# Down-projection weight preparation moved into the attention tail, with raw weights staged in dead weight slots, and a pipelined final combine

A Trainium2 kernel in raw Bass, reviewed for correctness before it was run.

## The reference

~~~python
import numpy as np
import jax
import jax.numpy as jnp
def _softmax(x, axis=-1):
    return jax.nn.softmax(x, axis=axis)
def _gelu(x):
    return jax.nn.gelu(x, approximate=True)
def _silu(x):
    return jax.nn.silu(x)
def _sigmoid(x):
    return jax.nn.sigmoid(x)
def _layernorm(x, axis=-1, eps=1e-05):
    m = jnp.mean(x, axis=axis, keepdims=True)
    v = jnp.var(x, axis=axis, keepdims=True)
    return (x - m) / jnp.sqrt(v + eps)
def _scatter_add(tgt, idx, src, axis=0):
    return tgt.at[idx].add(src)
def _segment_sum(src, seg, n):
    return jax.ops.segment_sum(src, seg, n)
kernel_name = 'mk_recurrent_d1_jaxref_r8_437048'
def setup_inputs(seed: int=0):
    np.random.seed(seed)
    _w = jnp.asarray
    def _L0_attn_setup():
        import jax, jax.numpy as jnp
        import numpy as np
        import math
        H = 16
        KV = 8
        D = 128
        HID = 256
        LAYER_IDX = 1
        LAMBDA_INIT = 0.8 - 0.6 * math.exp(-0.3 * LAYER_IDX)
        EPS = 1e-05
        key = jax.random.key(seed)
        ks = jax.random.split(key, 8)
        B, S = (2, 256)
        op_size = H * D + 2 * KV * D
        return {'hidden_states': jax.random.normal(ks[0], (B, S, HID), jnp.float32), 'Wqkv_w': jax.random.normal(ks[1], (op_size, HID), jnp.float32) * 0.02, 'Wqkv_b': jnp.zeros((op_size,), jnp.float32), 'lambda_q1': jax.random.normal(ks[2], (D,), jnp.float32) * 0.1, 'lambda_k1': jax.random.normal(ks[3], (D,), jnp.float32) * 0.1, 'lambda_q2': jax.random.normal(ks[4], (D,), jnp.float32) * 0.1, 'lambda_k2': jax.random.normal(ks[5], (D,), jnp.float32) * 0.1, 'subln_w': jnp.ones((2 * D,), jnp.float32), 'out_w': jax.random.normal(ks[6], (HID, H * D), jnp.float32) * 0.02, 'out_b': jnp.zeros((HID,), jnp.float32)}
    _L0_attn_in = _L0_attn_setup()
    def _L0_ffn_setup():
        import jax, jax.numpy as jnp
        import numpy as np
        HIDDEN = 256
        FFN = 704
        N_EXPERTS = 8
        TOP_K = 2
        BATCH, SEQ = (2, 256)
        key = jax.random.key(seed)
        ks = jax.random.split(key, 6)
        s_in = 1.0 / np.sqrt(HIDDEN)
        s_ffn = 1.0 / np.sqrt(FFN)
        return {'hidden_states': jax.random.normal(ks[0], (BATCH, SEQ, HIDDEN), jnp.float32), 'gate_w': jax.random.normal(ks[1], (N_EXPERTS, HIDDEN), jnp.float32) * s_in, 'w_in_gate': jax.random.normal(ks[2], (N_EXPERTS, FFN, HIDDEN), jnp.float32) * s_in, 'w_in_up': jax.random.normal(ks[3], (N_EXPERTS, FFN, HIDDEN), jnp.float32) * s_in, 'w_out': jax.random.normal(ks[4], (N_EXPERTS, HIDDEN, FFN), jnp.float32) * s_ffn, 'bias': jax.random.normal(ks[5], (HIDDEN,), jnp.float32) * 0.02}
    _L0_ffn_in = _L0_ffn_setup()
    _d = {'L0_attn_hidden_states': _L0_attn_in['hidden_states'], 'L0_attn_Wqkv_w': _L0_attn_in['Wqkv_w'], 'L0_attn_Wqkv_b': _L0_attn_in['Wqkv_b'], 'L0_attn_lambda_q1': _L0_attn_in['lambda_q1'], 'L0_attn_lambda_k1': _L0_attn_in['lambda_k1'], 'L0_attn_lambda_q2': _L0_attn_in['lambda_q2'], 'L0_attn_lambda_k2': _L0_attn_in['lambda_k2'], 'L0_attn_subln_w': _L0_attn_in['subln_w'], 'L0_attn_out_w': _L0_attn_in['out_w'], 'L0_attn_out_b': _L0_attn_in['out_b'], 'L0_ffn_gate_w': _L0_ffn_in['gate_w'], 'L0_ffn_w_in_gate': _L0_ffn_in['w_in_gate'], 'L0_ffn_w_in_up': _L0_ffn_in['w_in_up'], 'L0_ffn_w_out': _L0_ffn_in['w_out'], 'L0_ffn_bias': _L0_ffn_in['bias']}
    _x0 = _d['L0_attn_hidden_states']
    _d['L0_attn_hidden_states'] = jax.random.normal(jax.random.fold_in(jax.random.key(seed), 1), (8, 256, 256), dtype=_x0.dtype)
    del _x0
    return _d
def reference(L0_attn_hidden_states, L0_attn_Wqkv_w, L0_attn_Wqkv_b, L0_attn_lambda_q1, L0_attn_lambda_k1, L0_attn_lambda_q2, L0_attn_lambda_k2, L0_attn_subln_w, L0_attn_out_w, L0_attn_out_b, L0_ffn_gate_w, L0_ffn_w_in_gate, L0_ffn_w_in_up, L0_ffn_w_out, L0_ffn_bias):
    def _L0_attn_ref(hidden_states, Wqkv_w, Wqkv_b, lambda_q1, lambda_k1, lambda_q2, lambda_k2, subln_w, out_w, out_b):
        import jax, jax.numpy as jnp
        import numpy as np
        import math
        H = 16
        KV = 8
        D = 128
        HID = 256
        LAYER_IDX = 1
        LAMBDA_INIT = 0.8 - 0.6 * math.exp(-0.3 * LAYER_IDX)
        EPS = 1e-05
        B, S, _ = hidden_states.shape
        qkv = hidden_states @ Wqkv_w.T + Wqkv_b
        q, k, v = jnp.split(qkv, [H * D, H * D + KV * D], axis=-1)
        q = q.reshape(B, S, H // 2, 2, D)
        k = k.reshape(B, S, KV // 2, 2, D)
        v = v.reshape(B, S, KV // 2, 2 * D)
        rep = H // KV
        k = jnp.repeat(k, rep, axis=2)
        v = jnp.repeat(v, rep, axis=2)
        scale = D ** (-0.5)
        causal = jnp.tril(jnp.ones((S, S), bool))
        neg = jnp.finfo(jnp.float32).min
        def attn_map(qi, ki):
            s = jnp.einsum('bqhd,bkhd->bhqk', qi, ki) * scale
            s = jnp.where(causal, s, neg)
            return jax.nn.softmax(s, axis=-1)
        p1 = attn_map(q[:, :, :, 0], k[:, :, :, 0])
        p2 = attn_map(q[:, :, :, 1], k[:, :, :, 1])
        lam1 = jnp.exp(jnp.sum(lambda_q1 * lambda_k1))
        lam2 = jnp.exp(jnp.sum(lambda_q2 * lambda_k2))
        lam = lam1 - lam2 + LAMBDA_INIT
        p = p1 - lam * p2
        o = jnp.einsum('bhqk,bkhe->bqhe', p, v)
        rms = jax.lax.rsqrt(jnp.mean(o * o, axis=-1, keepdims=True) + EPS)
        o = o * rms * subln_w
        o = o * (1.0 - LAMBDA_INIT)
        o = o.reshape(B, S, H * D)
        return o @ out_w.T + out_b
    def _L0_ffn_ref(hidden_states, gate_w, w_in_gate, w_in_up, w_out, bias):
        import jax, jax.numpy as jnp
        import numpy as np
        HIDDEN = 256
        FFN = 704
        N_EXPERTS = 8
        TOP_K = 2
        BATCH, SEQ = (2, 256)
        B, S, D = hidden_states.shape
        x = hidden_states.reshape(-1, D)
        T = x.shape[0]
        logits = jnp.einsum('td,ed->te', x, gate_w)
        top_vals, top_idx = jax.lax.top_k(logits, TOP_K)
        top_w = jax.nn.softmax(top_vals, axis=-1)
        routes = jnp.zeros((T, N_EXPERTS), dtype=x.dtype)
        routes = routes.at[jnp.arange(T)[:, None], top_idx].set(top_w)
        out = jnp.zeros_like(x)
        for e in range(N_EXPERTS):
            g = jnp.einsum('td,fd->tf', x, w_in_gate[e])
            u = jnp.einsum('td,fd->tf', x, w_in_up[e])
            h = jax.nn.silu(g) * u
            y = jnp.einsum('tf,df->td', h, w_out[e])
            out = out + routes[:, e, None] * y
        out = out + bias
        return out.reshape(B, S, D)
    x = L0_attn_hidden_states
    xn = _layernorm(x, axis=-1)
    s = _L0_attn_ref(xn, L0_attn_Wqkv_w, L0_attn_Wqkv_b, L0_attn_lambda_q1, L0_attn_lambda_k1, L0_attn_lambda_q2, L0_attn_lambda_k2, L0_attn_subln_w, L0_attn_out_w, L0_attn_out_b)
    g = _silu(_L0_ffn_ref(xn, L0_ffn_gate_w, L0_ffn_w_in_gate, L0_ffn_w_in_up, L0_ffn_w_out, L0_ffn_bias))
    x = x + s * g
    return x
_drawn_inputs = setup_inputs
def setup_inputs(seed=0):
    import zlib
    import numpy as np
    out = dict(_drawn_inputs(seed))
    spreads = {'L0_attn_Wqkv_b': (0.0, 0.1),
     'L0_attn_subln_w': (1.0, 0.59),
     'L0_attn_out_b': (0.0, 0.362)}
    factors = {'L0_attn_lambda_q1': 8.0,
     'L0_attn_lambda_k1': 64.0,
     'L0_attn_lambda_q2': 64.0,
     'L0_attn_lambda_k2': 8.0,
     'L0_ffn_bias': 8.0}
    for name, (base, spread) in spreads.items():
        noise = np.random.default_rng([zlib.crc32(name.encode()), seed]).standard_normal(out[name].shape)
        drawn = base * np.exp(spread * noise) if base else spread * noise
        out[name] = jnp.asarray(drawn.astype(out[name].dtype))
    for name, factor in factors.items():
        out[name] = (out[name] * factor).astype(out[name].dtype)
    return out
~~~

## The kernel before

This version passed the check below.

Parts that the change does not touch are left out, as marked.

~~~python
import math
from contextlib import ExitStack
import concourse.bass as bass
from concourse import mybir
F32 = mybir.dt.float32
F16 = mybir.dt.float16
I32 = mybir.dt.int32
U32 = mybir.dt.uint32
ALU = mybir.AluOpType
ACT = mybir.ActivationFunctionType
AX = mybir.AxisListType.X
ds = bass.ds
P = 128
B, S, D = 8, 256, 256
T = B * S
NT = T // P
DK = D // P
NH = 8
HD = 128
VD = 256
NG = 4
NU = B * NG
NN = B * NH
NE = 8
FF = 704
FB = -(-FF // P)
H0 = [min(c * P, FF - P) for c in range(FB)]
GUW = 2 * FF
EB = 3
NS = 2 * T // P + NE - 1
NQ = NS // 4 + 1
SLOTS = NS * P
NPAD = (SLOTS - 2 * T) // P
XG = 4
XT = NT // XG
WGC = 4096 // NG
ROW = 516
LAMBDA_INIT = 0.8 - 0.6 * math.exp(-0.3)
EPS = 1e-5
WS = 64.0
ES = 32.0
HS = 16.0
SCALE = HD ** -0.5 / (WS * WS)
MASK = 65504.0
def build(nc, x, wqkv, qkb, vb, lam_in, sub, wo, outb, gw, wgu, wd, fbias, out):
    xrow_dram = nc.dram_tensor("xrow_dram", (SLOTS, ROW // 2), F32, kind="Internal").ap()
    y_dram = nc.dram_tensor("y_dram", (2 * T + NPAD * P, D), F32, kind="Internal").ap()
    xT_dram = nc.dram_tensor("xT_dram", (B * P, 4 * S), F16, kind="Internal").ap()
    s_dram = nc.dram_tensor("s_dram", (T, D), F32, kind="Internal").ap()
    with ExitStack() as ctx:
        def sb(name, shape, dt):
            return ctx.enter_context(nc.sbuf_tensor(name, shape, dt))
        def sem(name):
            return ctx.enter_context(nc.semaphore(name))
        GU = sb("GU", [P, NE, DK, 2, GUW], F16)
        gu32 = GU[:, :, :, :, :].rearrange("p e k h n -> p (e k h n)").bitcast(F32)
        EXP32 = DK * GUW
        WQ = gu32[:, 0:8192].rearrange("p (k n) -> p k n", k=DK)
        X0 = gu32[:, 3 * EXP32:3 * EXP32 + NT * D].rearrange("p (t d) -> p t d", t=NT)
        XR0 = 3 * EXP32 + NT * D
        XROW = gu32[:, XR0:XR0 + NT * 2 * ROW // 2].rearrange("p (t k w) -> p t k w", t=NT, k=2)
        XROWH = XROW.bitcast(F16)
        WO3 = gu32[:, XR0 + NT * ROW:XR0 + NT * ROW + 1024]
        PADR = gu32[:, 5632:5632 + NPAD * ROW // 2].rearrange("p (k w) -> p k w", k=NPAD)
        FX = gu32[:, 0:4096].rearrange("p (t d) -> p t d", t=NT)
        FSA = gu32[:, 4096:8192].rearrange("p (t d) -> p t d", t=NT)
        FY = gu32[:, 8192:16384].rearrange("p (k t d) -> p k t d", k=2, t=NT)
        W2 = sb("W2", [P, 24576], F16)
        wqh = W2[:, 0:8192].rearrange("p (k n) -> p k n", k=DK)
        wql = W2[:, 8192:16384].rearrange("p (k n) -> p k n", k=DK)
        woh = W2[:, 16384:20480].rearrange("p (t n) -> p t n", t=16)
        wol = W2[:, 20480:24576].rearrange("p (t n) -> p t n", t=16)
        WD = W2[:, :].rearrange("p (e h b n) -> p e h b n", e=NE, h=2, b=FB)
        stage = sb("stage", [P, 2, 1536], F32)
        stg = stage[:, :, :].rearrange("p a n -> p (a n)")
        WOC = [stg[:, 0:1024], stg[:, 1024:2048], stg[:, 2048:3072], WO3]
        WK = sb("WK", [P, 11264], F32)
        at = [0]
        def view(words, dt=F32):
            v = WK[:, at[0]:at[0] + words]
            at[0] += words
            assert at[0] <= 11264
            return v if dt == F32 else v.bitcast(dt)
        xT2 = WK[:, 11264 - 7 * 512:11264].bitcast(F16).rearrange("p (b k h t) -> p b k h t", b=B - 1, k=DK, h=2)
        rt = X0.rearrange("p t d -> p (t d)")
        at[0] = 0
        xT = view(512, F16).rearrange("p (k h t) -> p k h t", k=DK, h=2)
        qh = view(1024, F16).rearrange("p (u m t) -> p u m t", u=2, m=4)
        ql = view(1024, F16).rearrange("p (u m t) -> p u m t", u=2, m=4)
        kh = view(512, F16).rearrange("p (u m t) -> p u m t", u=2, m=2)
        kl = view(512, F16).rearrange("p (u m t) -> p u m t", u=2, m=2)
# ... lines 92 to 103 left out
        at[0] = 0
        xg = view(4 * ROW // 2).rearrange("p (b w) -> p b w", b=4)
        xgh = xg.bitcast(F16)
        xgT = view(512, F16).rearrange("p (b n) -> p b n", b=2)
        sg = view(2 * 768).rearrange("p (b n) -> p b n", b=2)
        h32 = view(2 * 768).rearrange("p (b n) -> p b n", b=2)
        hh = view(768, F16).rearrange("p (b n) -> p b n", b=2)
        hl = view(768, F16).rearrange("p (b n) -> p b n", b=2)
        yy = view(1024).rearrange("p (b n) -> p b n", b=4)
        ident16 = sb("ident16", [P, P], F16)
        ident32 = sb("ident32", [P, P], F32)
        maskl = sb("maskl", [P, P], F16)
        maskr = sb("maskr", [P, P], F16)
        sut = sb("sut", [P, P], F16)
        ones16 = sb("ones16", [P, P], F16)
        es_c = sb("es_c", [P, 1], F32)
        half_c = sb("half_c", [P, NT // 2], F32)
        ki = sb("ki", [P, NPAD], I32)
        kf = sb("kf", [P, NPAD], F32)
# ... lines 123 to 160 left out
        L = rview(NT, NE)
# ... lines 162 to 200 left out
        PS = ctx.enter_context(nc.psum_tensor("PS", [P, 8, 512], F32))
        PSH = [PS[:, i, :].bitcast(F16) for i in range(8)]
        bPJ = [PS[:, 0, :], PS[:, 1, :]]
        bS = PS[:, 2:4, :]
        GUP = PS[:, 0:6, :].rearrange("p (a b) n -> p a (b n)", a=2)
# ... lines 206 to 270 left out
        s_oT = sem("s_oT")
        s_oThi = sem("s_oThi")
        s_oTlo = sem("s_oTlo")
        s_heads_out = sem("s_heads_out")
        s_so_ready = sem("s_so_ready")
        s_s_out = sem("s_s_out")
        s_gu_in = [sem(f"s_gu_in{i}") for i in range(2)]
        s_gu_mul = sem("s_gu_mul")
        s_gu_split = sem("s_gu_split")
        s_wd_in = [sem(f"s_wd_in{i}") for i in range(2)]
        s_wdhi = sem("s_wdhi")
        s_wdlo = sem("s_wdlo")
        s_xg_in = [sem(f"s_xg_in{i}") for i in range(4)]
        s_xgTp = sem("s_xgTp")
        s_xgT_ready = sem("s_xgT_ready")
        s_gup = sem("s_gup")
        s_silu = sem("s_silu")
        s_hmul = sem("s_hmul")
        s_hTp = sem("s_hTp")
        s_hhi = sem("s_hhi")
        s_hlo = sem("s_hlo")
        s_yp = sem("s_yp")
        s_yev = sem("s_yev")
        s_y_out = [sem(f"s_y_out{i}") for i in range(4)]
        s_scatter_turn = sem("s_scatter_turn")
        s_fin_in = sem("s_fin_in")
        s_fin_sum = sem("s_fin_sum")
        s_fin_add = sem("s_fin_add")
        s_fin_mul = sem("s_fin_mul")
        s_fin_silu = sem("s_fin_silu")
        s_fin_done = sem("s_fin_done")
        s_fin_out = sem("s_fin_out")
        def pos(value):
            return not isinstance(value, int) or value > 0
        block = ctx.enter_context(nc.Block())
# ... lines 306 to 317 left out
        def ahead(b, j):
            u = b * NG + (j + 2) // 2
            return u, (j + 2) // 2 % NG, (j + 2) // 2 % 2
        def tiles(eng, step):
            for j in range(4):
                step(0, j)
# ... lines 324 to 329 left out
        def _(eng):
# ... lines 331 to 344 left out
            def load_gu(e, k):
                if pos(e * 8 + k * 4 - 4):
                    eng.wait_ge(s_gu_split, e * 8 + k * 4 - 4)
                src = wgu[ds(e, 1), :, k, :].rearrange("a p n -> (a p) n")
                eng.dma_start(stage[:, k, 0:GUW], src).then_inc(s_gu_in[k], 16)
            def store_s(b):
                eng.wait_ge(s_so_ready, b + 1)
                eng.dma_start(s_dram[ds(b * S, S), :].rearrange("(q p) d -> p q d", p=P),
                              so.rearrange("p (q d) -> p q d", q=2)).then_inc(s_s_out, 16)
            eng.wait_ge(s_wohi, 4)
            eng.wait_ge(s_wolo, 4)
# ... lines 356 to 359 left out
            with eng.Fori(1, B - 1) as b:
                if pos(b * 16):
                    eng.wait_ge(s_proj, b * 16)
                load_xT(b)
                load_gu(b, 1)
                store_s(b - 1)
                load_gu(b + 1, 0)
            eng.wait_ge(s_proj, (B - 1) * 16)
            load_xT(B - 1)
            load_gu(B - 1, 1)
            store_s(B - 2)
            store_s(B - 1)
            eng.wait_ge(s_s_out, 16 * B)
            eng.wait_ge(s_gu_split, 8 * NE)
            for e in range(NE):
                if e >= 2:
                    if pos(e - 1):
                        eng.wait_ge(s_wdhi, e - 1)
                    if pos(e - 1):
                        eng.wait_ge(s_wdlo, e - 1)
                st = stage[:, e % 2, :].rearrange("p (b n) -> p b n", b=FB)
                eng.dma_start(st, wd[e]).then_inc(s_wd_in[e % 2], 16)
            def load(t, j):
                if isinstance(t, int) and 4 * t + j >= NS:
                    return
                if pos(t * 16):
                    eng.wait_ge(s_y_out[j], t * 16)
                eng.dma_start(xg[:, j, :], xrow_dram[ds(t * (4 * P) + j * P, P), :]).then_inc(s_xg_in[j], 16)
            eng.wait_ge(s_scat_out, 16 * (2 * NT + NPAD))
            tiles(eng, load)
            for j in range(4):
                eng.wait_ge(s_y_out[j], 16 * ((NS + 3 - j) // 4))
            eng.dma_start(FX, x.rearrange("(t p) d -> p t d", p=P)).then_inc(s_fin_in, 16)
            eng.dma_start(FSA, s_dram.rearrange("(t p) d -> p t d", p=P)).then_inc(s_fin_in, 16)
            for k in range(2):
                eng.dma_start(FY[:, k, :, :], y_dram[k * T:k * T + T, :].rearrange("(t p) d -> p t d", p=P)).then_inc(s_fin_in, 16)
            for q in range(4):
                eng.wait_ge(s_fin_done, 2 * q + 2)
                eng.dma_start(out[q * 512:q * 512 + 512, :].rearrange("(t p) d -> p t d", p=P), FX[:, 4 * q:4 * q + 4, :]).then_inc(s_fin_out, 16)
            eng.wait_ge(s_fin_out, 64)
        @block.gpsimd
        def _(eng):
            eng.memset(ident16[:, :], 0.0).then_inc(s_consts, 1)
            eng.memset(ident32[:, :], 0.0).then_inc(s_consts, 1)
            eng.memset(maskl[:, :], 0.0).then_inc(s_consts, 1)
            eng.memset(maskr[:, :], 0.0).then_inc(s_consts, 1)
            eng.memset(sut[:, :], 1.0).then_inc(s_consts, 1)
            eng.wait_ge(s_consts, 5)
            for m, v in ((ident16, 1.0), (ident32, 1.0), (maskl, MASK)):
# ... lines 409 to 414 left out
            eng.memset(ones16[:, :], 1.0).then_inc(s_consts, 1)
            eng.memset(es_c[:, :], ES).then_inc(s_consts, 1)
            eng.memset(half_c[:, :], -0.5).then_inc(s_consts, 1)
            eng.iota(ki[:, :], pattern=[[P, NPAD]], base=0, channel_multiplier=1).then_inc(s_consts, 1)
            eng.iota(revi[:, :], pattern=[[-1, NE]], base=NE, channel_multiplier=0).then_inc(s_consts, 1)
            eng.iota(ti[:, :], pattern=[[1, NS]], base=0, channel_multiplier=0).then_inc(s_consts, 1)
            eng.wait_ge(s_consts, 16)
            eng.tensor_copy(rev[:, :], revi[:, :]).then_inc(s_kf_ready, 1)
# ... lines 423 to 435 left out
            def wo_lo(c):
                t = slice(4 * c, 4 * c + 4)
                eng.wait_ge(s_wohi, c + 1)
                eng.tensor_tensor(wol[:, t, :].rearrange("p a n -> p (a n)"), WOC[c],
                                  woh[:, t, :].rearrange("p a n -> p (a n)"), ALU.subtract).then_inc(s_wolo, 1)
            def dispatch(t):
                for k in range(2):
# ... lines 443 to 453 left out
            def value_lo(b, j):
# ... lines 455 to 458 left out
                eng.tensor_tensor(vl[:, up, :, :].rearrange("p t n -> p (t n)"), v32,
                                  vh[:, up, :, :].rearrange("p t n -> p (t n)"), ALU.subtract).then_inc(s_vlo_ready, 1)
            def split(b, j):
                if j >= NH:
# ... lines 463 to 470 left out
                if isinstance(b, int) and b == 0 and j == 0:
                    eng.wait_ge(s_wqlo, NG)
                eng.tensor_tensor(hi, w, sc, ALU.mult).then_inc(s_gu_mul, 1)
                eng.tensor_tensor(w, w, sc, ALU.mult).then_inc(s_gu_mul, 1)
                eng.wait_ge(s_gu_mul, b * 16 + (2 * j + 2))
                eng.tensor_tensor(lo, w, hi, ALU.subtract).then_inc(s_gu_split, 1)
            def root(b, j, lag):
                n, par = b * NH + j, (j + lag) % 2
# ... lines 479 to 493 left out
                elif j == NH // 2 and not isinstance(b, int):
                    eng.wait_ge(s_scat_out, 16 * (2 * NT + NPAD))
            value_lo(0, -1)
            for c in range(4):
                wo_lo(c)
            eng.wait_ge(s_slots_ready, 1)
            eng.wait_ge(s_fields, 3)
            eng.wait_ge(s_copied, 1)
            steps(eng, step)
            def scatter(t, j):
                i = t * 4 + j
                if isinstance(i, int) and i == 0:
                    return
                if pos(i):
                    eng.wait_ge(s_yev, i)
                eng.sem_inc(s_scatter_turn, 1)
                q = (j + 3) % 4
                eng.indirect_dma_start(y_dram, bass.IndirectOffsetOnAxis(ap=xg[:, q, 256:257].bitcast(U32), axis=0),
                                       yy[:, q, :], None).then_inc(s_y_out[q], 16)
            tiles(eng, scatter)
            for j in range(4):
                eng.wait_ge(s_y_out[j], 16 * ((NS + 3 - j) // 4))
        def three(o, ah, al_, bh, bl, first, last, **kw):
            nc.tensor.matmul(o, ah, bh, start=first, stop=False, **kw)
# ... lines 518 to 520 left out
        def _(eng):
# ... lines 522 to 541 left out
            def proj(b, j, i):
# ... lines 543 to 554 left out
                elif pos(u * 3 + (i + 1 if j % 2 else 0)):
                    eng.wait_ge(s_projhi, u * 3 + (i + 1 if j % 2 else 0))
                    eng.wait_ge(s_projlo, u * 3 + (i + 1 if j % 2 else 0))
                if j % 2 == 1 and i == 1:
                    vc = slice(g * WGC + 768, g * WGC + 768 + VD)
# ... lines 560 to 564 left out
                else:
                    c0 = g * WGC + (i * 256 if j % 2 == 0 else 512)
                    for m in range(2):
                        c = c0 + m * P
                        for k in range(DK):
                            l = three(bank[:, m * S:m * S + S], wqh[:, k, c:c + P], wql[:, k, c:c + P],
                                      xT[:, k, 0, :], xT[:, k, 1, :], k == 0, k == DK - 1)
                l.then_inc(s_proj, 1)
            def score(b, j):
                n = b * NH + j
# ... lines 575 to 672 left out
            def tile(t, j):
# ... lines 674 to 698 left out
                if not isinstance(i, int) or i < NS:
                    gate_up(1)
                    gate_up(2).then_inc(s_gup, 1)
                    if not isinstance(i, int) or i + 1 < NS:
                        xt(t, j + 1)
                if not isinstance(i, int) or i >= 1:
                    if pos(i):
                        eng.wait_ge(s_hhi, i)
                        eng.wait_ge(s_hlo, i)
                    if pos(i - 1):
                        eng.wait_ge(s_yev, i - 1)
                    for c in range(FB):
                        w = [WD[:, ds(e1, 1), h, c, :].rearrange("p a n -> p (a n)") for h in range(2)]
                        l = three(PS[:, 6, 0:D], hh[:, last, c * P:c * P + P], hl[:, last, c * P:c * P + P], w[0], w[1], c == 0, c == FB - 1)
                    l.then_inc(s_yp, 1)
            eng.wait_ge(s_gu_split, 8 * NE)
            eng.wait_ge(s_texp_ready, 1)
            eng.wait_ge(s_so_ready, B)
            xt(0, 0)
            eng.wait_ge(s_wdhi, NE)
            eng.wait_ge(s_wdlo, NE)
            tiles(eng, tile)
        @block.scalar
        def _(eng):
            act = eng.activation
            eng.dma_start(lam_s[:, :, :].rearrange("p a b -> p (a b)"), lam_in.partition_broadcast(P)).then_inc(s_small_in, 16)
            eng.dma_start(gw_s[:, :, :], gw).then_inc(s_small_in, 16)
            eng.dma_start(qkb_s[:, :], qkb).then_inc(s_small_in, 16)
            eng.dma_start(sub_s[:, :], sub).then_inc(s_small_in, 16)
            eng.wait_ge(s_small_in, 16 * 4)
            act(gwh[:, :, :], gw_s[:, :, :], ACT.Copy, scale=WS).then_inc(s_gw_ready, 1)
            act(qkb64[:, :], qkb_s[:, :], ACT.Copy, scale=WS).then_inc(s_lam_ready, 1)
            eng.dma_start(vb_s[:, :, :].rearrange("p a b -> p (a b)"), vb.partition_broadcast(P)).then_inc(s_bias_in, 16)
            eng.dma_start(ob_s[:, :], outb.partition_broadcast(P)).then_inc(s_bias_in, 16)
            eng.dma_start(fb_s[:, :], fbias.partition_broadcast(P)).then_inc(s_bias_in, 16)
            eng.wait_ge(s_achain, 2)
            act(sm[:, 2:3], sm[:, 0:1], ACT.Exp).then_inc(s_lam_ready, 1)
            act(sm[:, 3:4], sm[:, 1:2], ACT.Exp).then_inc(s_lam_ready, 1)
            def rows_hi(c):
                t = slice(c * XT, (c + 1) * XT)
                eng.wait_ge(s_xn_ready, c + 1)
                act(XROWH[:, t, 0, 0:512].rearrange("p t (k h d) -> p t k h d", k=DK, h=2)[:, :, :, 0, :],
                    X0[:, t, :].rearrange("p t (k d) -> p t k d", k=DK), ACT.Copy).then_inc(s_xhi_ready, 1)
            def rows_T(c):
                for t in range(c * XT, (c + 1) * XT):
                    b, tt = t // 2, t % 2
                    eng.wait_ge(s_pt0_ready, t + 1)
                    dst = (xT2[:, b - 1, :, :, :] if b else xT)[:, :, :, tt * P:tt * P + P]
                    act(dst, PSH[2 + t % 4][:, 0:512].rearrange("p (k h t) -> p k h t", k=DK, h=2), ACT.Copy).then_inc(s_xTev, 1)
            def wq_hi(g):
                cols = slice(g * WGC, (g + 1) * WGC)
                eng.wait_ge(s_wq_in[g], 16)
                act(wqh[:, :, cols], WQ[:, :, cols], ACT.Copy, scale=WS).then_inc(s_wqhi, 1)
            rows_hi(0)
            rows_hi(1)
            rows_T(0)
            rows_hi(2)
            rows_T(1)
            rows_hi(3)
            wq_hi(0)
            rows_T(2)
            rows_T(3)
            for g in range(1, NG):
                wq_hi(g)
            def project_hi(b, j, i):
                n = b * NH + j
                u, g, up = ahead(b, j)
                if not has_proj(n):
                    return
                if j % 2 == 1 and i == 1:
                    eng.wait_ge(s_v32_ready, u + 1)
                    if pos(n - 1):
                        eng.wait_ge(s_pv, n - 1)
                    act(vh[:, up, :, :].rearrange("p t n -> p (t n)"), v32, ACT.Copy).then_inc(s_vhi_ready, 1)
                    return
                eng.wait_ge(s_proj, n * 2 + (5 + i))
                if pos(n - j % 2):
                    eng.wait_ge(s_scores, n - j % 2)
                for m in range(2):
                    dst = qh[:, up, 2 * i + m, :] if j % 2 == 0 else kh[:, up, m, :]
# ... lines 779 to 794 left out
            def o_hi(b, j):
# ... lines 796 to 799 left out
                if pos(n - 3):
                    eng.wait_ge(s_heads_out, n - 3)
                act(oth[:, par, :], bOT, ACT.Copy).then_inc(s_oThi, 1)
            def p_hi(b, j):
                n, par = b * NH + j, (j + 1) % 2
# ... lines 805 to 807 left out
                if pos(n - 2):
                    eng.wait_ge(s_pv, n - 2)
                act(pth[:, par, :], bPT[:, 0:384], ACT.Copy).then_inc(s_pThi, 1)
            def squares(b, j):
                n, par = b * NH + j, (j + 1) % 2
# ... lines 813 to 833 left out
                l.then_inc(s_onorm, 1)
            def step(b, j):
                normalise(b, j, 2)
                p_hi(b, j)
                project_hi(b, j, 0)
                o_hi(b, j)
                exponentials(b, j)
                squares(b, j)
                project_hi(b, j, 1)
            eng.wait_ge(s_lam_ready, 4)
            project_hi(0, -2, 0)
            project_hi(0, -2, 1)
            eng.wait_ge(s_dd_ready, 1)
            act(ex, dd, ACT.Exp).then_inc(s_expw, 1)
            project_hi(0, -1, 0)
            project_hi(0, -1, 1)
            for c in range(4):
                eng.wait_ge(s_wo_scaled, c + 1)
                act(woh[:, 4 * c:4 * c + 4, :].rearrange("p a n -> p (a n)"), WOC[c], ACT.Copy).then_inc(s_wohi, 1)
            eng.wait_ge(s_xT_out, 16 * (B - 1))
            steps(eng, step)
            for e in range(NE):
                st = stage[:, e % 2, :].rearrange("p (b n) -> p b n", b=FB)
                eng.wait_ge(s_wd_in[e % 2], 16 * (e // 2 + 1))
                act(WD[:, e, 0, :, :], st, ACT.Copy, scale=ES).then_inc(s_wdhi, 1)
            def tile(t, j):
                i, par, last = t * 4 + j, j % 2, (j + 1) % 2
                if not isinstance(i, int) or i >= 1:
                    if pos(i):
                        eng.wait_ge(s_hTp, i)
                    if pos(i - 2):
                        eng.wait_ge(s_yp, i - 2)
                    act(hh[:, last, :], GUP[:, last, 0:768], ACT.Copy).then_inc(s_hhi, 1)
                if not isinstance(i, int) or i < NS:
                    eng.wait_ge(s_gup, i + 1)
                    if pos(i - 1):
                        eng.wait_ge(s_hmul, i - 1)
                    act(sg[:, par, 0:FF], GUP[:, par, 0:FF], ACT.Silu, scale=1.0 / ES).then_inc(s_silu, 1)
                if not isinstance(i, int) or i >= 1:
                    q = (j + 3) % 4
                    if pos(i):
                        eng.wait_ge(s_yp, i)
                    if pos((t + (j + 3) // 4 - 1) * 16):
                        eng.wait_ge(s_y_out[q], (t + (j + 3) // 4 - 1) * 16)
                    act(yy[:, q, :], PS[:, 6, 0:D], ACT.Copy, scale=xg[:, q, 257:258]).then_inc(s_yev, 1)
            tiles(eng, tile)
            for b in range(8):
                eng.wait_ge(s_fin_add, b + 1)
                act(FY[:, 1, 2 * b:2 * b + 2, :], FY[:, 0, 2 * b:2 * b + 2, :], ACT.Silu).then_inc(s_fin_silu, 1)
        @block.vector
        def _(eng):
            v = nc.vector
            def link(ins, chain):
                chain[1] += 1
                ins.then_inc(chain[0], 1)
                eng.wait_ge(chain[0], chain[1])
# ... lines 890 to 912 left out
            def rows_lo(c):
# ... lines 914 to 916 left out
                v.tensor_tensor(hl_[:, :, :, 1, :], X0[:, t, :].rearrange("p t (k d) -> p t k d", k=DK), hl_[:, :, :, 0, :],
                                ALU.subtract).then_inc(s_xrow_ready, 1)
            def wq_lo(g):
                cols = slice(g * WGC, (g + 1) * WGC)
                eng.wait_ge(s_wqhi, g + 1)
                v.scalar_tensor_tensor(out=wql[:, :, cols], in0=WQ[:, :, cols], scalar=WS, in1=wqh[:, :, cols],
                                       op0=ALU.mult, op1=ALU.subtract).then_inc(s_wqlo, 1)
            for h in range(2):
                for t in range(h * NT // 2, (h + 1) * NT // 2):
# ... lines 926 to 932 left out
                c = slice(h * NT // 2, (h + 1) * NT // 2)
                v.tensor_scalar(ve[:, c], mv[:, c, 1], EPS, None, ALU.add).then_inc(s_var_ready, 1)
            eng.wait_ge(s_small_in, 16 * 4)
            for i in range(2):
                v.tensor_tensor_reduce(out=lam_s[:, 2 * i, :], in0=lam_s[:, 2 * i, :], in1=lam_s[:, 2 * i + 1, :], scale=1.0, scalar=0.0,
                                       op0=ALU.mult, op1=ALU.add, accum_out=sm[:, i:i + 1]).then_inc(s_achain, 1)
            coefs[1] = 2
            v.tensor_scalar(sub_s[:, :], sub_s[:, :], (1.0 - LAMBDA_INIT) * WS, None, ALU.mult).then_inc(s_sub_ready, 1)
            eng.wait_ge(s_gw_ready, 1)
            v.scalar_tensor_tensor(out=gwl[:, :, :], in0=gw_s[:, :, :], scalar=WS, in1=gwh[:, :, :], op0=ALU.mult, op1=ALU.subtract).then_inc(s_gw_ready, 1)
            normalise_rows(0)
            normalise_rows(1)
# ... lines 945 to 952 left out
            def project_lo(b, j, i):
# ... lines 954 to 956 left out
                if j % 2 == 1 and i == 1:
                    eng.wait_ge(s_proj, u * 4 + 4)
                    if pos(u):
                        eng.wait_ge(s_vlo_ready, u)
                    v.tensor_tensor(v32.rearrange("p (t n) -> p t n", t=2), bPJ[1].rearrange("p (t n) -> p t n", t=2),
                                    vb_s[:, g, :].unsqueeze(1).to_broadcast([P, 2, VD]), ALU.add).then_inc(s_v32_ready, 1)
                    return
                eng.wait_ge(s_projhi, u * 3 + (i + 1 if j % 2 == 0 else 3))
                for m in range(2):
                    dst = ql[:, up, 2 * i + m, :] if j % 2 == 0 else kl[:, up, m, :]
# ... lines 967 to 978 left out
            for src, mm, q, kk, kmx, oh in ((L, m1, eq, key, km, oh1), (L2, m2, eq2, key2, km2, oh2)):
# ... lines 980 to 984 left out
                if src is L:
                    r(v.scalar_tensor_tensor(out=L2, in0=oh1, scalar=-3e38, in1=L, op0=ALU.mult, op1=ALU.add))
            v.tensor_tensor(dd, m2, m1, ALU.subtract).then_inc(s_dd_ready, 1)
            v.tensor_tensor(M16.rearrange("p (t e) -> p t e", t=NT), oh1, oh2, ALU.add).then_inc(s_M_ready, 1)
            project_lo(0, -2, 0)
            project_lo(0, -2, 1)
# ... lines 991 to 1018 left out
            r(v.tensor_tensor(w2, ex, w1, ALU.mult))
            v.tensor_scalar(XROW[:, :, 0, 257], w1, 1.0 / (HS * ES), None, ALU.mult).then_inc(s_fields, 1)
            v.tensor_scalar(XROW[:, :, 1, 257], w2, 1.0 / (HS * ES), None, ALU.mult).then_inc(s_fields, 1)
            def tile_experts():
                r(v.tensor_copy(tf[:, :], ti[:, :]))
# ... lines 1024 to 1031 left out
                    src = tep[m - 1]
                v.tensor_copy(texp[:, :], src).then_inc(s_texp_ready, 1)
            def pad_slots():
                r(v.tensor_tensor(free, base, tcx[:, 1, :], ALU.subtract))
                r(v.tensor_tensor(pg, kf[:, :].unsqueeze(2).to_broadcast([P, NPAD, NE]), free.unsqueeze(1).to_broadcast([P, NPAD, NE]), ALU.is_ge))
                r(v.tensor_tensor(pg2, pg, tc[:, 1, :].unsqueeze(1).to_broadcast([P, NPAD, NE]), ALU.mult))
                r(v.tensor_reduce(pr, pg2, AX, ALU.add))
                r(v.tensor_tensor(prs, pr, kf[:, :], ALU.add))
                v.tensor_copy(sp[:, :], prs).then_inc(s_pad_slots, 1)
            def maxima(b, j):
                n, par = b * NH + j, j % 2
                if not has(n, 0):
                    return
                eng.wait_ge(s_scores, n + 1)
                if pos(n - 1):
                    eng.wait_ge(s_exped, n - 1)
                for q in range(2):
                    c = slice(0, P) if q == 0 else slice(P, 3 * P)
                    last = v.tensor_reduce(mx[:, par, q, :], bS[:, :, c], AX, ALU.max)
                last.then_inc(s_maxed, 1)
                eng.wait_ge(s_maxed, n + 1)
                v.scalar_tensor_tensor(out=ngm[:, par, :, :], in0=mx[:, par, :, :], scalar=-SCALE, in1=lc[:, :, :],
                                       op0=ALU.mult, op1=ALU.add).then_inc(s_negm, 1)
            def o_lo(b, j):
                n, par = b * NH + j, j % 2
# ... lines 1057 to 1059 left out
                if pos(n - 3):
                    eng.wait_ge(s_heads_out, n - 3)
                v.tensor_tensor(otl[:, par, :], bOT, oth[:, par, :], ALU.subtract).then_inc(s_oTlo, 1)
            def p_lo(b, j):
                n, par = b * NH + j, (j + 1) % 2
# ... lines 1065 to 1067 left out
                if pos(n - 2):
                    eng.wait_ge(s_pv, n - 2)
                v.tensor_tensor(ptl[:, par, :], bPT[:, 0:384], pth[:, par, :], ALU.subtract).then_inc(s_pTlo, 1)
            def combine(b, j):
                n, par = b * NH + j, j % 2
# ... lines 1073 to 1092 left out
            def mean_square(b, j, lag):
# ... lines 1094 to 1097 left out
                if pos(n - lag - 1):
                    eng.wait_ge(s_rms, n - lag - 1)
                v.tensor_scalar(ms[:, par, :], ss[:, par, :], 1.0 / VD, EPS, ALU.mult, ALU.add).then_inc(s_meansq, 1)
            def out_coef(b, j, lag):
                n, par = b * NH + j, (j + lag) % 2
# ... lines 1103 to 1108 left out
            def rows_out(b, j):
# ... lines 1110 to 1113 left out
                if pos((bb - 1) * 16):
                    eng.wait_ge(s_s_out, (bb - 1) * 16)
                v.scalar_tensor_tensor(out=so.rearrange("p (q d) -> p q d", q=2), in0=bOUT.rearrange("p (q d) -> p q d", q=2),
                                       scalar=1.0 / WS, in1=ob_s[:, :].unsqueeze(1).to_broadcast([P, 2, D]),
                                       op0=ALU.mult, op1=ALU.add).then_inc(s_so_ready, 1)
            def step(b, j):
                out_coef(b, j, 2)
                maxima(b, j)
                p_lo(b, j)
                o_lo(b, j)
                project_lo(b, j, 0)
                combine(b, j)
                mean_square(b, j, 1)
                project_lo(b, j, 1)
                rows_out(b, j)
                if isinstance(b, int) and b == 0 and j == 0:
                    eng.wait_ge(s_xrow_ready, XG)
                    v.tensor_copy(XROWH[:, :, 1, 0:512], XROWH[:, :, 0, 0:512]).then_inc(s_copied, 1)
                    wq_lo(2)
                    wq_lo(3)
                if isinstance(b, int) and b == 0 and j == 1:
                    pad_slots()
                if isinstance(b, int) and b == 0 and j == 3:
                    tile_experts()
            eng.wait_ge(s_xT_out, 16 * (B - 1))
            steps(eng, step)
            for e in range(NE):
                st = stage[:, e % 2, :].rearrange("p (b n) -> p b n", b=FB)
                eng.wait_ge(s_wdhi, e + 1)
                v.scalar_tensor_tensor(out=WD[:, e, 1, :, :], in0=st, scalar=ES, in1=WD[:, e, 0, :, :], op0=ALU.mult, op1=ALU.subtract).then_inc(s_wdlo, 1)
            def xev(i, j):
                eng.wait_ge(s_xgTp, i + 1)
                if pos(i - 1):
                    eng.wait_ge(s_gup, i - 1)
                v.tensor_copy(xgT[:, j % 2, :], PSH[7][:, 0:512]).then_inc(s_xgT_ready, 1)
            xev(0, 0)
            def tile(t, j):
                i, par, last = t * 4 + j, j % 2, (j + 1) % 2
                if not isinstance(i, int) or i >= 1:
                    if pos(i):
                        eng.wait_ge(s_hhi, i)
                    if pos(i - 2):
                        eng.wait_ge(s_yp, i - 2)
                    v.tensor_tensor(hl[:, last, :], GUP[:, last, 0:768], hh[:, last, :], ALU.subtract).then_inc(s_hlo, 1)
                if not isinstance(i, int) or i + 1 < NS:
                    xev(i + 1, j + 1)
                if not isinstance(i, int) or i < NS:
                    eng.wait_ge(s_silu, i + 1)
                    if pos(i - 1):
                        eng.wait_ge(s_hTp, i - 1)
                    v.scalar_tensor_tensor(out=h32[:, par, 0:FF], in0=GUP[:, par, FF:GUW], scalar=HS / ES, in1=sg[:, par, 0:FF],
                                           op0=ALU.mult, op1=ALU.mult).then_inc(s_hmul, 1)
            tiles(eng, tile)
            eng.wait_ge(s_fin_in, 64)
            bias = fb_s[:, :].unsqueeze(1).to_broadcast([P, 2, D])
            for b in range(8):
                t = slice(2 * b, 2 * b + 2)
                link(v.tensor_tensor(FY[:, 0, t, :], FY[:, 0, t, :], FY[:, 1, t, :], ALU.add), fsum)
                v.tensor_tensor(FY[:, 0, t, :], FY[:, 0, t, :], bias, ALU.add).then_inc(s_fin_add, 1)
            for b in range(8):
                t = slice(2 * b, 2 * b + 2)
                eng.wait_ge(s_fin_silu, b + 1)
                link(v.tensor_tensor(FSA[:, t, :], FSA[:, t, :], FY[:, 1, t, :], ALU.mult), fmul)
                v.tensor_tensor(FX[:, t, :], FX[:, t, :], FSA[:, t, :], ALU.add).then_inc(s_fin_done, 1)
def kernel(**inputs):
    import numpy as np
    import concourse.bacc as bacc
    from concourse.bass_utils import run_bass_kernel_spmd
    g = {k[3:]: np.asarray(a) for k, a in inputs.items()}
    c = np.ascontiguousarray
    wg = g["ffn_w_in_gate"].transpose(0, 2, 1).reshape(NE, DK, P, FF).transpose(0, 2, 1, 3)
    wu = g["ffn_w_in_up"].transpose(0, 2, 1).reshape(NE, DK, P, FF).transpose(0, 2, 1, 3)
    wd = np.zeros((NE, P, FB, D), np.float32)
# ... lines 1187 to 1205 left out
    aps = {k: nc.dram_tensor(f"in_{k}", a.shape, mybir.dt.from_np(a.dtype), kind="ExternalInput").ap() for k, a in arrays.items()}
    out = nc.dram_tensor("out_0", (T, D), F32, kind="ExternalOutput").ap()
# ... lines 1208 to 1211 left out
~~~

## The change

The change hides the loading and hi/lo splitting of the eight down-projection experts behind the end of attention and the first expert tile. Raw weights are parked in `W2` slots whose attention weights are dead and in `stage`; expert 3 is split on GpSimd, and the tensor engine waits only for the expert each tile needs. The attention output is prefetched into a new `FS` view while the expert tiles run. The final combine uses a partition-contiguous row layout and eight pipelined chunks, each with its own semaphore.

~~~diff
--- before.py
+++ after.py
@@ -62,25 +62,26 @@
         XROWH = XROW.bitcast(F16)
         WO3 = gu32[:, XR0 + NT * ROW:XR0 + NT * ROW + 1024]
         PADR = gu32[:, 5632:5632 + NPAD * ROW // 2].rearrange("p (k w) -> p k w", k=NPAD)
         FX = gu32[:, 0:4096].rearrange("p (t d) -> p t d", t=NT)
-        FSA = gu32[:, 4096:8192].rearrange("p (t d) -> p t d", t=NT)
-        FY = gu32[:, 8192:16384].rearrange("p (k t d) -> p k t d", k=2, t=NT)
+        FY = gu32[:, 4096:12288].rearrange("p (k t d) -> p k t d", k=2, t=NT)
+        stage = sb("stage", [P, 2, 1536], F32)
         W2 = sb("W2", [P, 24576], F16)
         wqh = W2[:, 0:8192].rearrange("p (k n) -> p k n", k=DK)
         wql = W2[:, 8192:16384].rearrange("p (k n) -> p k n", k=DK)
         woh = W2[:, 16384:20480].rearrange("p (t n) -> p t n", t=16)
         wol = W2[:, 20480:24576].rearrange("p (t n) -> p t n", t=16)
+        slots = W2[:, :].bitcast(F32).rearrange("p (e n) -> p e n", e=NE)
+        WDRAW = [slots[:, 2, :], slots[:, 3, :], slots[:, 4, :], stage[:, 0, :], stage[:, 1, :], slots[:, 7, :], stage[:, 0, :], stage[:, 1, :]]
         WD = W2[:, :].rearrange("p (e h b n) -> p e h b n", e=NE, h=2, b=FB)
-        stage = sb("stage", [P, 2, 1536], F32)
         stg = stage[:, :, :].rearrange("p a n -> p (a n)")
         WOC = [stg[:, 0:1024], stg[:, 1024:2048], stg[:, 2048:3072], WO3]
-        WK = sb("WK", [P, 11264], F32)
+        WK = sb("WK", [P, 11272], F32)
         at = [0]
         def view(words, dt=F32):
             v = WK[:, at[0]:at[0] + words]
             at[0] += words
-            assert at[0] <= 11264
+            assert at[0] <= 11272
             return v if dt == F32 else v.bitcast(dt)
         xT2 = WK[:, 11264 - 7 * 512:11264].bitcast(F16).rearrange("p (b k h t) -> p b k h t", b=B - 1, k=DK, h=2)
         rt = X0.rearrange("p t d -> p (t d)")
         at[0] = 0
@@ -109,8 +110,9 @@
         h32 = view(2 * 768).rearrange("p (b n) -> p b n", b=2)
         hh = view(768, F16).rearrange("p (b n) -> p b n", b=2)
         hl = view(768, F16).rearrange("p (b n) -> p b n", b=2)
         yy = view(1024).rearrange("p (b n) -> p b n", b=4)
+        FS = view(4096).rearrange("p (t d) -> p t d", t=NT)
         ident16 = sb("ident16", [P, P], F16)
         ident32 = sb("ident32", [P, P], F32)
         maskl = sb("maskl", [P, P], F16)
         maskr = sb("maskr", [P, P], F16)
@@ -276,9 +278,11 @@
         s_s_out = sem("s_s_out")
         s_gu_in = [sem(f"s_gu_in{i}") for i in range(2)]
         s_gu_mul = sem("s_gu_mul")
         s_gu_split = sem("s_gu_split")
-        s_wd_in = [sem(f"s_wd_in{i}") for i in range(2)]
+        s_wd_in = [sem(f"s_wd_in{i}") for i in range(NE)]
+        s_wd_mul = sem("s_wd_mul")
+        s_wd_pool = sem("s_wd_pool")
         s_wdhi = sem("s_wdhi")
         s_wdlo = sem("s_wdlo")
         s_xg_in = [sem(f"s_xg_in{i}") for i in range(4)]
         s_xgTp = sem("s_xgTp")
@@ -292,9 +296,11 @@
         s_yp = sem("s_yp")
         s_yev = sem("s_yev")
         s_y_out = [sem(f"s_y_out{i}") for i in range(4)]
         s_scatter_turn = sem("s_scatter_turn")
-        s_fin_in = sem("s_fin_in")
+        s_fin_x_in = sem("s_fin_x_in")
+        s_fin_s_in = sem("s_fin_s_in")
+        s_fin_y_in = [sem(f"s_fin_y_in{i}") for i in range(NT // 2)]
         s_fin_sum = sem("s_fin_sum")
         s_fin_add = sem("s_fin_add")
         s_fin_mul = sem("s_fin_mul")
         s_fin_silu = sem("s_fin_silu")
@@ -367,37 +373,52 @@
             eng.wait_ge(s_proj, (B - 1) * 16)
             load_xT(B - 1)
             load_gu(B - 1, 1)
             store_s(B - 2)
-            store_s(B - 1)
-            eng.wait_ge(s_s_out, 16 * B)
+            def load_wd(e):
+                eng.dma_start(WDRAW[e], wd[e]).then_inc(s_wd_in[e], 16)
+            eng.wait_ge(s_gu_split, 8 * NE - 4)
+            load_wd(3)
+            eng.wait_ge(s_proj, 2 * NN)
+            load_wd(0)
+            load_wd(1)
+            load_wd(2)
             eng.wait_ge(s_gu_split, 8 * NE)
-            for e in range(NE):
-                if e >= 2:
-                    if pos(e - 1):
-                        eng.wait_ge(s_wdhi, e - 1)
-                    if pos(e - 1):
-                        eng.wait_ge(s_wdlo, e - 1)
-                st = stage[:, e % 2, :].rearrange("p (b n) -> p b n", b=FB)
-                eng.dma_start(st, wd[e]).then_inc(s_wd_in[e % 2], 16)
+            load_wd(4)
             def load(t, j):
                 if isinstance(t, int) and 4 * t + j >= NS:
                     return
                 if pos(t * 16):
                     eng.wait_ge(s_y_out[j], t * 16)
                 eng.dma_start(xg[:, j, :], xrow_dram[ds(t * (4 * P) + j * P, P), :]).then_inc(s_xg_in[j], 16)
             eng.wait_ge(s_scat_out, 16 * (2 * NT + NPAD))
-            tiles(eng, load)
+            eng.wait_ge(s_scores, NN)
+            for j in range(4):
+                load(0, j)
+            store_s(B - 1)
+            load_wd(5)
+            eng.wait_ge(s_wd_pool, 1)
+            load_wd(6)
+            eng.wait_ge(s_wdlo, 5)
+            load_wd(7)
+            eng.wait_ge(s_s_out, 16 * B)
+            eng.dma_start(FS, s_dram.rearrange("(p t) d -> p t d", p=P)).then_inc(s_fin_s_in, 16)
+            with eng.Fori(1, NS // 4) as t:
+                for j in range(4):
+                    load(t, j)
+            for j in range(NS % 4):
+                load(NS // 4, j)
+            eng.wait_ge(s_gup, NS)
+            eng.dma_start(FX, x.rearrange("(p t) d -> p t d", p=P)).then_inc(s_fin_x_in, 16)
             for j in range(4):
                 eng.wait_ge(s_y_out[j], 16 * ((NS + 3 - j) // 4))
-            eng.dma_start(FX, x.rearrange("(t p) d -> p t d", p=P)).then_inc(s_fin_in, 16)
-            eng.dma_start(FSA, s_dram.rearrange("(t p) d -> p t d", p=P)).then_inc(s_fin_in, 16)
-            for k in range(2):
-                eng.dma_start(FY[:, k, :, :], y_dram[k * T:k * T + T, :].rearrange("(t p) d -> p t d", p=P)).then_inc(s_fin_in, 16)
-            for q in range(4):
-                eng.wait_ge(s_fin_done, 2 * q + 2)
-                eng.dma_start(out[q * 512:q * 512 + 512, :].rearrange("(t p) d -> p t d", p=P), FX[:, 4 * q:4 * q + 4, :]).then_inc(s_fin_out, 16)
-            eng.wait_ge(s_fin_out, 64)
+            y2 = y_dram[0:2 * T, :].rearrange("(k p t) d -> p k t d", k=2, p=P)
+            for b in range(NT // 2):
+                eng.dma_start(FY[:, :, 2 * b:2 * b + 2, :], y2[:, :, 2 * b:2 * b + 2, :]).then_inc(s_fin_y_in[b], 16)
+            for b in range(NT // 2):
+                eng.wait_ge(s_fin_done, b + 1)
+                eng.dma_start(out.rearrange("(p t) d -> p t d", p=P)[:, 2 * b:2 * b + 2, :], FX[:, 2 * b:2 * b + 2, :]).then_inc(s_fin_out, 16)
+            eng.wait_ge(s_fin_out, 16 * (NT // 2))
         @block.gpsimd
         def _(eng):
             eng.memset(ident16[:, :], 0.0).then_inc(s_consts, 1)
             eng.memset(ident32[:, :], 0.0).then_inc(s_consts, 1)
@@ -499,8 +520,17 @@
             eng.wait_ge(s_slots_ready, 1)
             eng.wait_ge(s_fields, 3)
             eng.wait_ge(s_copied, 1)
             steps(eng, step)
+            w = WDRAW[3]
+            hi, lo = (WD[:, 3, h, :, :].rearrange("p b n -> p (b n)") for h in range(2))
+            sc = es_c[:, 0:1].to_broadcast([P, FB * D])
+            eng.wait_ge(s_wd_in[3], 16)
+            eng.wait_ge(s_wdlo, 2)
+            eng.tensor_tensor(hi, w, sc, ALU.mult).then_inc(s_wd_mul, 1)
+            eng.tensor_tensor(w, w, sc, ALU.mult).then_inc(s_wd_mul, 1)
+            eng.wait_ge(s_wd_mul, 2)
+            eng.tensor_tensor(lo, w, hi, ALU.subtract).then_inc(s_wd_pool, 1)
             def scatter(t, j):
                 i = t * 4 + j
                 if isinstance(i, int) and i == 0:
                     return
@@ -706,18 +736,17 @@
                         eng.wait_ge(s_hhi, i)
                         eng.wait_ge(s_hlo, i)
                     if pos(i - 1):
                         eng.wait_ge(s_yev, i - 1)
+                    eng.wait_ge(s_wdlo, e1 + 1)
                     for c in range(FB):
                         w = [WD[:, ds(e1, 1), h, c, :].rearrange("p a n -> p (a n)") for h in range(2)]
                         l = three(PS[:, 6, 0:D], hh[:, last, c * P:c * P + P], hl[:, last, c * P:c * P + P], w[0], w[1], c == 0, c == FB - 1)
                     l.then_inc(s_yp, 1)
             eng.wait_ge(s_gu_split, 8 * NE)
             eng.wait_ge(s_texp_ready, 1)
             eng.wait_ge(s_so_ready, B)
             xt(0, 0)
-            eng.wait_ge(s_wdhi, NE)
-            eng.wait_ge(s_wdlo, NE)
             tiles(eng, tile)
         @block.scalar
         def _(eng):
             act = eng.activation
@@ -759,8 +788,15 @@
             rows_T(2)
             rows_T(3)
             for g in range(1, NG):
                 wq_hi(g)
+            def wd_hi(e):
+                eng.wait_ge(s_wd_in[e], 16)
+                if e in (2, 4):
+                    eng.wait_ge(s_wdlo, e - 1)
+                if e == 7:
+                    eng.wait_ge(s_wdlo, 6)
+                act(WD[:, e, 0, :, :].rearrange("p b n -> p (b n)"), WDRAW[e], ACT.Copy, scale=ES).then_inc(s_wdhi, 1)
             def project_hi(b, j, i):
                 n = b * NH + j
                 u, g, up = ahead(b, j)
                 if not has_proj(n):
@@ -839,8 +875,10 @@
                 o_hi(b, j)
                 exponentials(b, j)
                 squares(b, j)
                 project_hi(b, j, 1)
+                if isinstance(b, int) and b == B - 1 and j >= NH:
+                    wd_hi(j - NH)
             eng.wait_ge(s_lam_ready, 4)
             project_hi(0, -2, 0)
             project_hi(0, -2, 1)
             eng.wait_ge(s_dd_ready, 1)
@@ -851,12 +889,10 @@
                 eng.wait_ge(s_wo_scaled, c + 1)
                 act(woh[:, 4 * c:4 * c + 4, :].rearrange("p a n -> p (a n)"), WOC[c], ACT.Copy).then_inc(s_wohi, 1)
             eng.wait_ge(s_xT_out, 16 * (B - 1))
             steps(eng, step)
-            for e in range(NE):
-                st = stage[:, e % 2, :].rearrange("p (b n) -> p b n", b=FB)
-                eng.wait_ge(s_wd_in[e % 2], 16 * (e // 2 + 1))
-                act(WD[:, e, 0, :, :], st, ACT.Copy, scale=ES).then_inc(s_wdhi, 1)
+            wd_hi(2)
+            wd_hi(4)
             def tile(t, j):
                 i, par, last = t * 4 + j, j % 2, (j + 1) % 2
                 if not isinstance(i, int) or i >= 1:
                     if pos(i):
@@ -868,17 +904,20 @@
                     eng.wait_ge(s_gup, i + 1)
                     if pos(i - 1):
                         eng.wait_ge(s_hmul, i - 1)
                     act(sg[:, par, 0:FF], GUP[:, par, 0:FF], ACT.Silu, scale=1.0 / ES).then_inc(s_silu, 1)
+                if isinstance(i, int) and i == 0:
+                    for e in (5, 6, 7):
+                        wd_hi(e)
                 if not isinstance(i, int) or i >= 1:
                     q = (j + 3) % 4
                     if pos(i):
                         eng.wait_ge(s_yp, i)
                     if pos((t + (j + 3) // 4 - 1) * 16):
                         eng.wait_ge(s_y_out[q], (t + (j + 3) // 4 - 1) * 16)
                     act(yy[:, q, :], PS[:, 6, 0:D], ACT.Copy, scale=xg[:, q, 257:258]).then_inc(s_yev, 1)
             tiles(eng, tile)
-            for b in range(8):
+            for b in range(NT // 2):
                 eng.wait_ge(s_fin_add, b + 1)
                 act(FY[:, 1, 2 * b:2 * b + 2, :], FY[:, 0, 2 * b:2 * b + 2, :], ACT.Silu).then_inc(s_fin_silu, 1)
         @block.vector
         def _(eng):
@@ -1037,8 +1076,12 @@
                 r(v.tensor_tensor(pg2, pg, tc[:, 1, :].unsqueeze(1).to_broadcast([P, NPAD, NE]), ALU.mult))
                 r(v.tensor_reduce(pr, pg2, AX, ALU.add))
                 r(v.tensor_tensor(prs, pr, kf[:, :], ALU.add))
                 v.tensor_copy(sp[:, :], prs).then_inc(s_pad_slots, 1)
+            def wd_lo(e):
+                eng.wait_ge(s_wdhi, e + 1 if e < 3 else e)
+                hi, lo = (WD[:, e, h, :, :].rearrange("p b n -> p (b n)") for h in range(2))
+                v.scalar_tensor_tensor(out=lo, in0=WDRAW[e], scalar=ES, in1=hi, op0=ALU.mult, op1=ALU.subtract).then_inc(s_wdlo, 1)
             def maxima(b, j):
                 n, par = b * NH + j, j % 2
                 if not has(n, 0):
                     return
@@ -1125,8 +1168,10 @@
                 combine(b, j)
                 mean_square(b, j, 1)
                 project_lo(b, j, 1)
                 rows_out(b, j)
+                if isinstance(b, int) and b == B - 1 and j >= NH:
+                    wd_lo(j - NH)
                 if isinstance(b, int) and b == 0 and j == 0:
                     eng.wait_ge(s_xrow_ready, XG)
                     v.tensor_copy(XROWH[:, :, 1, 0:512], XROWH[:, :, 0, 0:512]).then_inc(s_copied, 1)
                     wq_lo(2)
@@ -1136,12 +1181,12 @@
                 if isinstance(b, int) and b == 0 and j == 3:
                     tile_experts()
             eng.wait_ge(s_xT_out, 16 * (B - 1))
             steps(eng, step)
-            for e in range(NE):
-                st = stage[:, e % 2, :].rearrange("p (b n) -> p b n", b=FB)
-                eng.wait_ge(s_wdhi, e + 1)
-                v.scalar_tensor_tensor(out=WD[:, e, 1, :, :], in0=st, scalar=ES, in1=WD[:, e, 0, :, :], op0=ALU.mult, op1=ALU.subtract).then_inc(s_wdlo, 1)
+            wd_lo(2)
+            eng.wait_ge(s_wd_pool, 1)
+            eng.sem_inc(s_wdlo, 1)
+            wd_lo(4)
             def xev(i, j):
                 eng.wait_ge(s_xgTp, i + 1)
                 if pos(i - 1):
                     eng.wait_ge(s_gup, i - 1)
@@ -1162,20 +1207,30 @@
                     if pos(i - 1):
                         eng.wait_ge(s_hTp, i - 1)
                     v.scalar_tensor_tensor(out=h32[:, par, 0:FF], in0=GUP[:, par, FF:GUW], scalar=HS / ES, in1=sg[:, par, 0:FF],
                                            op0=ALU.mult, op1=ALU.mult).then_inc(s_hmul, 1)
+                if isinstance(i, int) and i == 0:
+                    for e in (5, 6, 7):
+                        wd_lo(e)
             tiles(eng, tile)
-            eng.wait_ge(s_fin_in, 64)
             bias = fb_s[:, :].unsqueeze(1).to_broadcast([P, 2, D])
-            for b in range(8):
+            def before_gate(b):
                 t = slice(2 * b, 2 * b + 2)
+                eng.wait_ge(s_fin_y_in[b], 16)
                 link(v.tensor_tensor(FY[:, 0, t, :], FY[:, 0, t, :], FY[:, 1, t, :], ALU.add), fsum)
                 v.tensor_tensor(FY[:, 0, t, :], FY[:, 0, t, :], bias, ALU.add).then_inc(s_fin_add, 1)
-            for b in range(8):
+            def after_gate(b):
                 t = slice(2 * b, 2 * b + 2)
                 eng.wait_ge(s_fin_silu, b + 1)
-                link(v.tensor_tensor(FSA[:, t, :], FSA[:, t, :], FY[:, 1, t, :], ALU.mult), fmul)
-                v.tensor_tensor(FX[:, t, :], FX[:, t, :], FSA[:, t, :], ALU.add).then_inc(s_fin_done, 1)
+                link(v.tensor_tensor(FY[:, 1, t, :], FS[:, t, :], FY[:, 1, t, :], ALU.mult), fmul)
+                v.tensor_tensor(FX[:, t, :], FX[:, t, :], FY[:, 1, t, :], ALU.add).then_inc(s_fin_done, 1)
+            eng.wait_ge(s_fin_s_in, 16)
+            eng.wait_ge(s_fin_x_in, 16)
+            for b in range(NT // 2):
+                before_gate(b)
+                if b >= 1:
+                    after_gate(b - 1)
+            after_gate(NT // 2 - 1)
 def kernel(**inputs):
     import numpy as np
     import concourse.bacc as bacc
     from concourse.bass_utils import run_bass_kernel_spmd
~~~

## The check

The check is the build for the chip, then a run in the instruction-level simulator with its race detector on. The run must end, and the outputs must be finite and agree with the reference within bounds. The ways it can end:

A. it passes
B. a data race: two accesses to the same memory (SBUF, PSUM or DRAM) that nothing orders, a PSUM bank conflict among them
C. a semaphore race: a wait that different increments can meet, or an increment or clear that is not ordered with a wait and can change what the wait sees
D. deadlock or hang: instructions wait on each other for ever, whether the build finds the cycle, the simulator stops, or the run times out
E. NaN or inf turns up in an output or on the way
F. wrong values: finite, but they differ from the reference by more than the check allows
G. a read of memory that was never written or still holds another tile's data, or an access out of bounds
H. the build refuses the kernel: no space, an operand or instruction that the hardware rules do not allow, or a check of the builder such as low-precision accumulation
I. the chip stops the program with an error

## The review, before the run

**Slots and raw weights.** A slot is 1536 fp32 words.
- Slots 0–4 end at word 7680, inside `wqh`/`wql`. Raw 0, 1 and 2 go to slots 2, 3 and 4 after `eng.wait_ge(s_proj, 2 * NN)`, which is 128 = 8×16. Safe.
- Slots 5–7 touch `woh`/`wol`. `load_wd(5)` follows `store_s(B - 1)`, which waits for `s_so_ready` 8. Safe.
- Raw 3 takes stage 0 after `s_gu_split` 60 (the k=0 quarters of expert 7), and raw 4 takes stage 1 after 64. Safe.
- Stage 0 is refilled after `s_wd_pool` 1, and stage 1 after `s_wdlo` 5. Safe.
- GpSimd overwrites slot 3 (raw 1) after `s_wdlo` 2. `wd_hi(7)` overwrites slot 7 (raw 5) after `s_wdlo` 6. Safe.

**Counts.** `s_wdhi` runs 0, 1, 2, 4, 5, 6, 7 and reaches 7. `e + 1 if e < 3 else e` matches each step. `s_wdlo` should mean: 1, 2, 3 for experts 0–2, 4 for the pool's expert 3, then 5–8.

**Least trusted place.** The fourth count does not come from a vector instruction:

`wd_lo(2)` / `eng.wait_ge(s_wd_pool, 1)` / `eng.sem_inc(s_wdlo, 1)`

- `wd_lo(2)` increments `s_wdlo` when it completes. The following `sem_inc` is bare.
- The Trainium skill, "PSUM — Partial Sum Buffer", says a sequencer-only increment waits only until earlier instructions are dispatched. It is therefore no completion signal.
- The wait between them does not help, because the pool chain depends only on `eng.wait_ge(s_wdlo, 2)`, that is, on experts 0 and 1.
- So count 3 can come from `wd_lo(2)` or from the `sem_inc`.
- `wd_hi(4)` waits for exactly 3 (`e - 1`) and then overwrites slot 4, where `wd_lo(2)` reads raw expert 2.
- PE's `eng.wait_ge(s_wdlo, e1 + 1)` with `e1 == 2` has the same ambiguity.
- Thresholds 2, 4, 5, 6, 7 and 8 each have a fixed set of increments.
- By time the pool's three 1536-element operations probably finish well after `wd_lo(2)`, so the values would likely be right. The order rests on timing alone. The code treats same-engine completion as needing a wait elsewhere (`link`, `s_wd_mul`).

**WK reuse.**
- `xg` covers words 0–1032, over `xT` and part of `qh`. The first loads wait for `s_scores` 64, after every projection and score. Safe.
- The FFN views end at 7176, and `FS` fills 7176–11272 exactly. It loads after `s_s_out` 128. Safe.
- Expert tiles may now start while `store_s(B - 1)` still reads `so`. `so` is in the omitted views; it is safe if it lies above word 7176, as a late attention view probably does.

**Deadlock.** Sync reaches `load_wd(7)` without waiting for any tile. In `tile(0,0)`, `wd_hi(7)` needs `wd_lo(5)`, which needs `wd_hi(5)`, and both come earlier in their streams. In the tail steps `wd_lo(0)` needs only scalar's step 8. No cycle found.

**Loads.** Four at t=0, `Fori(1, 9)` gives 32, and the remainder is 3, which makes 39 = `NS`. `s_y_out` totals of 10, 10, 10 and 9 tiles match.

**Final phase.**
- `FX` overwrites GU after `s_gup` 39. `FY` loads after all `s_y_out`.
- `x`, `s_dram`, `y2` and `out` all use row p*16+t, so tokens agree.
- Each chunk has its own `s_fin_y_in[b]`. `s_fin_add` orders the adds before scalar overwrites `FY[:, 1]`. `s_fin_out` reaches 128.

**Build.**
- `WDRAW[e]` is [128, 1536], while `wd[e]` looks like [128, 6, 256]. Element counts match; a strict shape check in the builder would refuse it.
- WK grows by 32 bytes, and about 17 semaphores are added. Both are probably fine.
- `e1 + 1` as a wait value resembles the loop-register waits already in use.

**Numerics.** The hi/lo split and the `ES` scale are unchanged. No uninitialised read was found.

Chances: A 36%, B 7%, C 42%, D 2%, E 1%, F 2%, G 2%, H 7%, I 1%.

Forecast: C

## The result

The version failed with a semaphore race.

~~~text
SemaphoreRace: DVE (I-7734) increments semaphore 194:s_wdlo from 3 to 4 and is not ordered after Activation (I-6432)'s wait for it >= 3, which can be met by DVE (I-7732) (incremented it to 3) and also by this update: on hardware the wait may pass after either.
~~~

## The repair

A later version passed the same check. Against the failing version:

~~~diff
--- before.py
+++ after.py
@@ -1177,18 +1177,19 @@
                     wq_lo(2)
                     wq_lo(3)
                 if isinstance(b, int) and b == 0 and j == 1:
                     pad_slots()
                 if isinstance(b, int) and b == 0 and j == 3:
                     tile_experts()
             eng.wait_ge(s_xT_out, 16 * (B - 1))
             steps(eng, step)
             wd_lo(2)
+            eng.wait_ge(s_wdlo, 3)
             eng.wait_ge(s_wd_pool, 1)
             eng.sem_inc(s_wdlo, 1)
             wd_lo(4)
             def xev(i, j):
                 eng.wait_ge(s_xgTp, i + 1)
                 if pos(i - 1):
                     eng.wait_ge(s_gup, i - 1)
                 v.tensor_copy(xgT[:, j % 2, :], PSH[7][:, 0:512]).then_inc(s_xgT_ready, 1)
             xev(0, 0)
~~~

## Why

**The lines.** On the vector engine, after `steps(eng, step)`:

`wd_lo(2)` / `eng.wait_ge(s_wd_pool, 1)` / `eng.sem_inc(s_wdlo, 1)` / `wd_lo(4)`

On the scalar engine, `wd_hi(4)` takes the branch `if e in (2, 4):` and runs `eng.wait_ge(s_wdlo, e - 1)`, a wait for 3. It is the only scalar wait for 3 on that semaphore in the printed code, so it is almost surely I-6432.

**The arithmetic.** The increments of `s_wdlo` are counted in stream order.
- `wd_lo(0)` brings it to 1 and `wd_lo(1)` to 2.
- `wd_lo(2)` brings it to 3. This matches I-7732, which "incremented it to 3".
- The bare `sem_inc`, which stands for expert 3, brings it to 4. This matches I-7734.

That was the order in the simulated run, but nothing in the code enforces it. `wd_lo(2)` increments when its `scalar_tensor_tensor` completes. The `sem_inc` is a separate instruction that does not wait for that completion.

The wait between them is on GpSimd's last operation for expert 3. GpSimd needs `eng.wait_ge(s_wd_in[3], 16)`, `eng.wait_ge(s_wdlo, 2)` and its own `s_wd_mul`. None of these depends on `wd_lo(2)`. So `s_wd_pool` may already be 1 when `wd_lo(2)` is issued, and the `sem_inc` may then produce the value 3. Either increment can meet the scalar wait, which is what the message says.

**What the wait protects.** `WDRAW[2]` is `slots[:, 4, :]`, the raw weights of expert 2. `wd_hi(4)` writes `WD[:, 4, 0]`, which is the first 768 of the 1536 words of that slot. Its wait for 3 is meant to say that `wd_lo(2)` has finished reading. If the count of 3 comes from the `sem_inc`, the scalar engine may overwrite those words while `wd_lo(2)` still reads them.

The tensor engine's `eng.wait_ge(s_wdlo, e1 + 1)` reads the same ambiguous count when `e1` is 2, but another wait stands in front of it: that engine has already waited for `s_hlo` to reach at least 1, which the vector engine first raises in `tile(0, 1)`, after `wd_lo(7)` in its stream. The message names only the scalar wait.

Counts above 3 are not ambiguous. Reaching 4 takes both `wd_lo(2)` and the `sem_inc`. A wait for 2 is safe as well, because the `sem_inc` cannot run before GpSimd has seen 2.

**The repair.** It is one line, `eng.wait_ge(s_wdlo, 3)`, placed between `wd_lo(2)` and the wait on `s_wd_pool`. The `sem_inc` comes later in the same stream, so this wait can only be met by `wd_lo(0)`, `wd_lo(1)` and `wd_lo(2)`. The `sem_inc` can then only move the count from 3 to 4. The scalar wait may still pass late, when the value is already 4, but `wd_lo(2)` has finished in either case.

This cures the fault rather than silencing the check, because a count of `e + 1` regains its meaning "experts 0 to `e` are done" for every waiter. The repair has no other lines. The slot layout, the new load order, the `FS` view and the chunked final phase are unchanged, and that version passed.

**Not settled.** The instruction numbers are not tied to source lines by anything printed; the match rests on engine, semaphore and values. Whether the tensor engine's wait would also have been reported was not run.

## On a chip

It could do harm: the Trainium skill, "PSUM — Partial Sum Buffer", states that semaphore operations run on the sequencer, which waits only until earlier engine instructions are dispatched, so the bare increment could precede completion of `wd_lo(2)` and let slot 4 be overwritten during the read. Where a word is overwritten before it is read, the low-half weights of expert 2 would be wrong; whether and how often the timing allows it on a chip was not run.

## The review in hindsight

The review named the cause and the letter. The deciding step was asking which increments can produce the value 3. It saw that `eng.sem_inc(s_wdlo, 1)` is not attached to `wd_lo(2)`, that the `s_wd_pool` chain depends only on count 2, and that `wd_hi(4)` waits for exactly 3. It also tied that wait to the overwrite of slot 4.

One remark was weaker: "By time the pool's three 1536-element operations probably finish well after `wd_lo(2)`". That would hold if both started together once the count is 2. In the code `wd_lo(2)` first waits for `s_wdhi` to reach 3, and so for `eng.wait_ge(s_wd_in[2], 16)` on the scalar engine. GpSimd does not need that load: it waits for count 2 and for `s_wd_in[3]`, whose load sync issues earlier. A late load of expert 2 could let GpSimd finish first. The simulated run did take the order the review expected, and the detector objected all the same.

## What to carry to other kernels

When one semaphore counts work from several sources, list for each awaited value every increment that can produce it, not only the final total. A standalone `sem_inc` after an engine instruction is not held until that instruction completes. If it continues the same count, check that a wait for the previous value, or another wait or an explicit drain that proves that instruction complete, stands in front of it, and that only the intended earlier increments can produce the previous value. A wait in between on another engine's semaphore helps only if that engine's work depends on the completion of the instruction in question.
